# A change to a kernel

A Trainium2 kernel in raw Bass. Each change is traced through the code before it is run; then its result is given, and at the end why.

## The inputs

The reference program's inputs, by name, type and shape:

~~~text
x: float32 [4, 512, 256]
ctx_1024: float32 [4, 1601, 256]
mask_SxS2_ik0: int32 [512, 1601]
g_xattn: float32 [1]
g_ffn: float32 [1]
L0_xattn_Wq: float32 [256, 256]
L0_xattn_bq: float32 [256]
L0_xattn_Wk: float32 [256, 256]
L0_xattn_bk: float32 [256]
L0_xattn_Wv: float32 [256, 256]
L0_xattn_bv: float32 [256]
L0_xattn_Wo: float32 [256, 256]
L0_xattn_bo: float32 [256]
L0_ffn_W1: float32 [1024, 256]
L0_ffn_b1: float32 [1024]
L0_ffn_W2: float32 [256, 1024]
L0_ffn_b2: float32 [256]
~~~

## The kernel

This version passes the check below. Parts that the changes do not touch are left out, as marked.

~~~python
from contextlib import ExitStack
import concourse.bass as bass
from concourse import mybir
F32 = mybir.dt.float32
F32R = mybir.dt.float32r
BF16 = mybir.dt.bfloat16
I32 = mybir.dt.int32
ALU = mybir.AluOpType
ACT = mybir.ActivationFunctionType
AX = mybir.AxisListType
P = 128
BATCH, TOK, D = 4, 512, 256
KEYS = 1601
FF = 1024
TT = TOK // P
DC = D // P
KT = -(-KEYS // P)
KREM = KEYS - (KT - 1) * P
KEYS2 = KEYS + KEYS % 2
FT = FF // P
NCH = 4
CW = -(-KEYS2 // NCH)
CW += CW % 2
CSTART = [0] + [KEYS2 - (NCH - 1 - c) * (CW - 2) - (CW - 2) for c in range(1, NCH)]
CEND = CSTART[1:] + [KEYS2]
NS = TT * NCH
AHEAD = 2 * NCH
HALF = 2 * 4 * P
EPS = 1e-5
SCALE = 0.25
MASKED = -float(2.0 ** 127)
RSQRT_SEED = 0x5F3759DF
EB = 4
SB = 2
PRO = (["WqT", "WkT", "M", "UC", "X0", "X1", "C0", "C1", "Q0", "Q1"]
       + [f"C{i}" for i in range(2, 8)] + ["S1", "WvT", "Wvo", "bvo"])
PRO_SCORES = {"C3": [0], "C5": [1], "C7": [2, 3], "S1": [4, 5], "WvT": [6, 7]}
SCORE = {n: [f"T{n - AHEAD}"] for n in range(AHEAD, NS)}
KEY = [{0: ["T8"], 1: ["T9"], 2: ["T10"], 3: ["T11"], 4: ["T12"], 5: ["T13"], 6: ["T14"],
        7: ["T15"], 8: ["C0"], 9: ["X0"], 10: ["X1"], 11: ["C1"], 12: ["Q0"]},
       {0: ["Q1"], 1: ["C2", "O0"], 2: ["C3"], 3: ["N0"], 4: ["C4"], 5: ["C5", "N1"], 6: ["C6"],
        7: ["C7", "N2"], 9: ["N3"], 10: ["Y0"]}]
TAIL = ["H0", "O1", "H1", "N4", "H2", "F0", "N5", "H3", "F1", "N6", "Y1", "F2", "N7", "H4",
        "F3", "H5", "H6", "F4", "H7", "F5", "F6", "F7"]
FIRST_SCORE = {13: ["A0", "A1"]}
FIRST_KEY = [{5: ["A2", "A3"], 9: ["S2"]}, {2: ["B0", "B1"], 5: ["B2", "B3", "O0"]}]
def uses(first, last):
    def keep(names):
        return [u for u in names if not (last and u[0] in "XQCN") and not (first and u == "O0")]
    plan = {"score": {n: SCORE[n] + (FIRST_SCORE.get(n, []) if first else []) for n in SCORE}}
    plan["key"] = [{k: keep(KEY[h].get(k, [])) + (FIRST_KEY[h].get(k, []) if first else [])
                    for k in range(KT)} for h in range(2)]
    plan["tail"] = [u for u in TAIL if not (last and u[0] == "N")]
    order = sum(plan["score"].values(), [])
    for h in range(2):
        order += sum(plan["key"][h].values(), [])
    order += plan["tail"]
    return plan, [u for u in order if u[0] not in "NF"]
FIRST_PLAN, FIRST = uses(True, False)
MID_PLAN, MID = uses(False, False)
LAST_PLAN, LAST = uses(False, True)
ALONE = ("O", "W", "U", "b", "S", "A", "B")
def by_act(name):
    return name == "Wvo" or name[0] not in ALONE
class Batch:
    def __init__(self, b):
        self.b = b
        self.first = isinstance(b, int) and b == 0
        self.last = isinstance(b, int) and b == BATCH - 1
        self.plan, self.order = ((FIRST_PLAN, FIRST) if self.first else
                                 (LAST_PLAN, LAST) if self.last else (MID_PLAN, MID))
    def base(self, order_len, first_len, pro_len):
        if self.first:
            return pro_len
        return (self.b - 1) * order_len + (pro_len + first_len)
    def use(self, name):
        return self.base(len(MID), len(FIRST), len(PRO)) + self.order.index(name)
    def bank(self, name):
        at = 0 if self.first else len(FIRST)
        return (len(PRO) + at + self.order.index(name)) % EB
    def hi(self, name):
        n = [sum(map(by_act, o)) for o in (MID, FIRST, PRO)]
        return self.base(*n) + sum(map(by_act, self.order[:self.order.index(name)]))
assert len(MID) % EB == 0 and NS % SB == 0
def pro_hi(name):
    return sum(map(by_act, PRO[:PRO.index(name)]))
LN_STEPS = 2 + 3 + 3 * 3
ROW_STEPS = 2
GAIN_STEPS = 3
BODY_STEPS = 3 * LN_STEPS + ROW_STEPS + GAIN_STEPS
def build(nc, x, ctx_in, mask, g_x, g_f, Wq, bq, Wk, bk, Wv, bv, Wo, bo, W1, b1, W2, b2, out):
    with ExitStack() as stack:
        def sb(name, shape, dt):
            return stack.enter_context(nc.sbuf_tensor(name, shape, dt))
        def sem(name):
            return stack.enter_context(nc.semaphore(name))
        place = [(nc.sbuf_base + 31) // 32 * 32]
        def region(name, shape, dt):
            n = 1
            for s in shape[1:]:
                n *= s
            at = place[0]
            place[0] += (n * (2 if dt == BF16 else 4) + 31) // 32 * 32
            return nc.alloc_sbuf_tensor_at(name, shape, dt, offset=at), at
        def alias(name, shape, dt, at):
            return nc.alloc_sbuf_tensor_at(name, shape, dt, offset=at)
        pt_hi, pt_at = region("pt_hi", [P, KT, TOK], F32R)
        pt_lo, pt_lo_at = region("pt_lo", [P, KT, TOK], F32R)
        c_hi, _ = region("c_hi", [P, KT, D], F32R)
        c_lo, _ = region("c_lo", [P, KT, D], F32R)
        cT_hi, _ = region("cT_hi", [P, DC, KEYS2], F32R)
        cT_lo, _ = region("cT_lo", [P, DC, KEYS2], F32R)
        raw, _ = region("raw", [P, KT, D], F32)
        probs, _ = region("probs", [P, 2, KEYS], F32)
        mbias, _ = region("mbias", [P, TT, KEYS], BF16)
        qT_hi, _ = region("qT_hi", [P, DC, TOK], F32R)
# ... lines 117 to 130 left out
        U, _ = region("U", [P, D], F32)
# ... lines 132 to 168 left out
        w1raw = alias("w1raw", [P, FT, D], F32, hid_at)
        w2raw = alias("w2raw", [P, DC, FF], F32, hid_at)
        s_ps = [stack.enter_context(nc.psum_tensor(f"s_ps{i}", [P, 512], F32)) for i in range(SB)]
        e_ps = [stack.enter_context(nc.psum_tensor(f"e_ps{i}", [P, 512], F32)) for i in range(EB)]
        acc = [stack.enter_context(nc.psum_tensor(f"acc{i}", [P, 512], F32)) for i in range(2)]
        e_full, e_hi, e_free = sem("e_full"), sem("e_hi"), sem("e_free")
        s_full, s_biased, s_masked = sem("s_full"), sem("s_biased"), sem("s_masked")
        max_ready, exp_done = sem("max_ready"), sem("exp_done")
# ... lines 177 to 185 left out
        mask_ready = sem("mask_ready")
        w1_loaded, w2_loaded, gate_ready = sem("w1_loaded"), sem("w2_loaded"), sem("gate_ready")
        const_ready, ident_zero = sem("const_ready"), sem("ident_zero")
        tern_minus, tern_sum, tern = sem("tern_minus"), sem("tern_sum"), sem("tern")
# ... lines 190 to 196 left out
        def of(ap, b, pat):
            return ap[bass.ds(b, 1)].rearrange(pat)
        def f32(ap):
            return ap.bitcast(F32)
        def key_tiles(piece):
            return slice(4 * piece, min(4 * piece + 4, KT)), P if piece < 3 else KREM
        def weight_half(h):
            if h < 2:
                return w1raw[:, 4 * h:4 * h + 4, :], tmp[:].rearrange("p (f d) -> p f d", d=D)
            return (w2raw[:, :, (h - 2) * 512:(h - 1) * 512],
                    tmp[:].rearrange("p (c f) -> p c f", c=DC))
        block = stack.enter_context(nc.Block())
        @block.sync
        def _(sp):
            def load_x(dst, b, done):
                sp.dma_start(dst[:], of(xv, b, "b p t d -> (b p) t d")).then_inc(done, 16)
            def load_context(b):
                sp.dma_start(raw[:, 0:KT - 1, :],
                             of(cfull, b, "b p t d -> (b p) t d")).then_inc(raw_loaded, 16)
                sp.dma_start(raw[0:KREM, KT - 1, :],
                             of(crem, b, "b p d -> (b p) d")).then_inc(raw_loaded, 16)
            def load_weight(i, w, done):
                sp.dma_start(wraw[:, i, :, :], w.rearrange("(c p) n -> p c n", p=P)
                             ).then_inc(done, 16)
            def load_column(dst, src, done):
                sp.dma_start(dst[:], src.rearrange("(c p) -> p c", p=P),
                             allow_slow_non_contiguous=True).then_inc(done, 16)
            load_weight(0, Wq, qk_loaded)
            load_weight(1, Wk, qk_loaded)
            load_x(xl, 0, xl_loaded)
            load_column(bkc, bk, qk_bias_loaded)
            load_column(bqc, bq, qk_bias_loaded)
            load_context(0)
            for t in range(TT):
                sp.dma_start(mask_i[:, t, :], mask[t * P:(t + 1) * P, :]
                             ).then_inc(mask_loaded[t], 16)
                if t == 1:
                    for i, g in enumerate((g_x, g_f)):
                        sp.dma_start(graw[:, i:i + 1], g.partition_broadcast(P)
                                     ).then_inc(bias_loaded, 16)
                    load_column(bvc, bv, bias_loaded)
                    load_weight(2, Wv, vo_loaded)
                    load_weight(3, Wo, vo_loaded)
                    for dst, src in ((tb1, bo), (tb2, b2)):
                        sp.dma_start(dst[:], src.partition_broadcast(P)).then_inc(bias_loaded, 16)
                    load_column(b1c, b1, bias_loaded)
                if t == 2:
                    sp.dma_start(w1raw[:], W1.rearrange("(t p) d -> p t d", p=P)
                                 ).then_inc(w1_loaded, 16)
            def batch(b):
                at = Batch(b)
                if not at.last:
                    if at.first:
                        sp.wait_ge(r_ready, 1)
                    else:
                        sp.wait_ge(e_full, at.base(len(MID), len(FIRST), len(PRO)))
                    load_x(xl, b + 1, xl_loaded)
                if not at.first:
                    sp.wait_ge(out_stored, b * (16 * 2))
                load_x(xr, b, xr_loaded)
                if at.first:
                    sp.wait_ge(e_full, at.use("A3") + 1)
                    sp.dma_start(w2raw[:], W2.rearrange("(c p) f -> p c f", p=P)
                                 ).then_inc(w2_loaded, 16)
                if not at.last:
                    sp.wait_ge(c_split, 4 * b + 4)
                    if at.first:
                        sp.wait_ge(e_full, len(PRO))
                    load_context(b + 1)
                for h in range(2):
                    sp.wait_ge(y_taken, b * TT + 2 * h + 2)
                    sp.dma_start(of(ov, b, "b p t d -> (b p) t d")[:, 2 * h:2 * h + 2, :],
                                 xr[:, 2 * h:2 * h + 2, :]).then_inc(out_stored, 16)
            batch(0)
            with sp.Fori(1, BATCH - 1) as b:
                batch(b)
            batch(BATCH - 1)
            sp.wait_ge(out_stored, BATCH * 2 * 16)
        @block.gpsimd
        def _(pool):
            nc.gpsimd.memset(ident[:], 0.0).then_inc(ident_zero, 1)
            nc.gpsimd.memset(ones[:], 1.0).then_inc(const_ready, 1)
            nc.gpsimd.memset(pgate[:], 0.0).then_inc(const_ready, 1)
            nc.gpsimd.memset(f32(cT_hi[:, :, KEYS:KEYS2]), 0.0).then_inc(const_ready, 1)
            nc.gpsimd.memset(f32(cT_lo[:, :, KEYS:KEYS2]), 0.0).then_inc(const_ready, 1)
            pool.wait_ge(ident_zero, 1)
            nc.gpsimd.affine_select(out=ident[:], in_=ident[:], compare_op=ALU.not_equal, fill=1.0,
                                    base=0, pattern=[[-1, P]],
                                    channel_multiplier=1).then_inc(const_ready, 1)
            pool.wait_ge(const_ready, 5)
            def split_context(b):
                for piece in range(4):
                    k, n = key_tiles(piece)
                    pool.wait_ge(c_hi_ready, 4 * b + (piece + 1))
                    nc.gpsimd.tensor_tensor(c_lo[0:n, k, :], raw[0:n, k, :], f32(c_hi[0:n, k, :]),
                                            ALU.subtract).then_inc(c_split, 1)
            def ternarise(half):
                w, t = weight_half(half)
                pool.wait_ge(tern_minus, half + 1)
                nc.gpsimd.tensor_tensor(t, t, w, ALU.add).then_inc(tern_sum, 1)
                pool.wait_ge(tern_sum, half + 1)
                nc.gpsimd.tensor_tensor(w, w, t, ALU.subtract).then_inc(tern, 1)
            def batch(b):
                at = Batch(b)
                split_context(b)
                if at.first:
                    for half in range(4):
                        ternarise(half)
                pool.wait_ge(e_free, PRO.index("bvo") + 1)
                pool.wait_ge(xr_loaded, 16 * b + 16)
                for t in range(TT):
                    ins = nc.gpsimd.tensor_tensor(xr[:, t, :], xr[:, t, :], tb1[:], ALU.add)
                ins.then_inc(xb_ready, 1)
                for h in range(2):
                    pool.wait_ge(xn2_ready, 2 * b + (h + 1))
                    for t in range(2 * h, 2 * h + 2):
                        ins = nc.gpsimd.tensor_tensor(xr[:, t, :], xr[:, t, :], tb2[:], ALU.add)
                    ins.then_inc(x1b_ready, 1)
            pool.wait_ge(raw_loaded, 32)
            for piece in range(4):
                k, n = key_tiles(piece)
                nc.gpsimd.tensor_copy(c_hi[0:n, k, :], raw[0:n, k, :]).then_inc(c_hi_ready, 1)
            batch(0)
            with pool.Fori(1, BATCH - 1) as b:
                batch(b)
            batch(BATCH - 1)
        @block.tensor
        def _(pe):
            def begin(count, name, bank):
                if isinstance(count, int) and count < EB:
                    return e_ps[bank]
                pe.wait_ge(e_free, count + (1 - EB))
                return e_ps[bank]
            def turn(out_, in_, n):
                return nc.tensor.transpose(out_, in_, ident[0:n, 0:n])
            def split_product(ps, parts, start, stop):
                for i, (l, r) in enumerate(parts):
                    ins = nc.tensor.matmul(ps, l, r, start=start and i == 0,
                                           stop=stop and i == len(parts) - 1)
                return ins
            def scores(b, n):
                t, c = divmod(n, NCH)
                if not (isinstance(b, int) and b == 0 and n < SB):
                    pe.wait_ge(s_masked, b * NS + (n - SB + 1))
                if t == 0:
                    g = min((CEND[c] - 1) // 512, 3)
                    if isinstance(b, int) and b == 0:
                        pe.wait_ge(e_free, max(PRO.index(f"C{2 * g + 1}"), PRO.index("Q1")) + 1)
                        pe.wait_ge(const_ready, 5)
                    else:
                        pe.wait_ge(e_free, Batch(b - 1).use(f"C{2 * g + 1}") + 1)
                parts = []
                for d in range(DC):
                    q = slice(t * P, (t + 1) * P)
                    k = slice(CSTART[c], CEND[c])
                    parts += [(qT_hi[:, d, q], cT_hi[:, d, k]), (qT_lo[:, d, q], cT_hi[:, d, k]),
                              (qT_hi[:, d, q], cT_lo[:, d, k])]
                split_product(s_ps[c % SB][:, 0:CEND[c] - CSTART[c]], parts, True, True
                              ).then_inc(s_full, 1)
            def exchange(count, name, bank, b):
                kind, i = name[0], int(name[1:]) if name[1:].isdigit() else 0
                ps = begin(count, name, bank)
                if kind == "T":
                    t, c = divmod(i, 4)
                    pe.wait_ge(exp_done, 2 * TT * b + (2 * t + c // 2 + 1))
                    for j, k in enumerate(range(4 * c, min(4 * c + 4, KT))):
                        n = min(P, KEYS - k * P)
                        ins = turn(ps[0:n, j * P:(j + 1) * P],
                                   probs[:, t % 2, k * P:k * P + n], P)
                elif kind == "X":
                    pe.wait_ge(xn_ready, b + 1)
                    for t in range(TT):
                        ins = turn(ps[:, t * P:(t + 1) * P], xl[:, t, i * P:(i + 1) * P], P)
                elif kind == "Y":
                    pe.wait_ge(xn2_ready, 2 * b + (i + 1))
                    for d in range(DC):
                        for j in range(2):
                            ins = turn(ps[:, (2 * d + j) * P:(2 * d + j + 1) * P],
                                       xn2[:, 2 * i + j, d * P:(d + 1) * P], P)
                elif kind == "C":
                    g, d = divmod(i, DC)
                    pe.wait_ge(raw_loaded, 32 * b + 32)
                    for j, k in enumerate(range(4 * g, min(4 * g + 4, KT))):
                        n = min(P, KEYS - k * P)
                        ins = turn(ps[:, j * P:j * P + n], raw[0:n, k, d * P:(d + 1) * P], n)
                elif kind == "Q":
                    if isinstance(b, int) and b == 0:
                        pe.wait_ge(e_free, PRO.index("X1") + 1)
                    else:
                        pe.wait_ge(e_free, Batch(b - 1).use("X1") + 1)
                    parts = []
                    for d in range(DC):
# ... lines 389 to 392 left out
                elif kind == "O":
                    pe.wait_ge(attn_split, 2 * b + (i + 1))
                    for j in range(2):
                        q = slice((2 * i + j) * P, (2 * i + j + 1) * P)
# ... lines 397 to 402 left out
                elif kind == "H":
                    h, g = divmod(i, 4)
                    if g == 0:
                        pe.wait_ge(e_free, Batch(b).use(f"Y{h}") + 1)
                    q = slice(2 * h * P, 2 * (h + 1) * P)
                    for j in range(2):
# ... lines 409 to 413 left out
                elif name in ("WqT", "WkT", "WvT"):
                    w = ("WqT", "WkT", "WvT").index(name)
                    pe.wait_ge(vo_loaded if w == 2 else qk_loaded, 32)
                    for e in range(DC):
                        for r in range(DC):
                            ins = turn(ps[:, e * D + r * P:e * D + (r + 1) * P],
                                       wraw[:, w, r, e * P:(e + 1) * P], P)
                elif name in ("M", "Wvo"):
                    pe.wait_ge(e_free, count)
                    w = 0 if name == "M" else 2
                    for r in range(DC):
# ... lines 425 to 429 left out
                elif name == "UC":
                    pe.wait_ge(rep_ready, 1)
                    for col, w, left, right in (
                            (0, D, lambda e: rep[:, 0, e, :], lambda e: wT[:, 0, e, :]),
# ... lines 434 to 439 left out
                elif name == "bvo":
                    pe.wait_ge(rep_ready, 2)
                    for e in range(DC):
                        ins = nc.tensor.matmul(ps[:, 0:D], rep[:, 1, e, :], wraw[:, 3, e, :],
                                               start=e == 0, stop=e == DC - 1)
                elif kind == "S":
                    pe.wait_ge(wsum_ready, i)
                    ins = nc.tensor.matmul(ps[:, 0:1], ones[:], wsum[:], start=True, stop=True)
                elif kind == "A":
                    pe.wait_ge(tern, i // 2 + 1)
                    for f in range(4):
                        ins = turn(ps[:, f * P:(f + 1) * P],
                                   w1raw[:, 4 * (i // 2) + f, (i % 2) * P:(i % 2 + 1) * P], P)
                elif kind == "B":
                    pe.wait_ge(tern, 2 + i // 2 + 1)
                    for f in range(2):
                        for d in range(DC):
                            at = (2 * i + f) * P
                            ins = turn(ps[:, f * D + d * P:f * D + (d + 1) * P],
                                       w2raw[:, d, at:at + P], P)
                ins.then_inc(e_full, 1)
            def prologue():
                pe.wait_ge(const_ready, 5)
                for i, name in enumerate(PRO):
                    exchange(i, name, i % EB, 0)
                    for n in PRO_SCORES.get(name, []):
                        scores(0, n)
            def one(at, name):
                b = at.b + 1 if name[0] in "XQC" else at.b
                exchange(at.use(name), name, at.bank(name), b)
            def attend(at, h):
                if not at.first:
                    pe.wait_ge(y_taken, (at.b - 1) * TT + (2 * h + 2))
                q = slice(2 * h * P, 2 * (h + 1) * P)
                for k in range(KT):
                    if k % 4 == 0:
                        pe.wait_ge(c_split, 4 * at.b + (k // 4 + 1))
                        pe.wait_ge(e_free, at.use(f"T{8 * h + 4 + k // 4}") + 1)
                    n = min(P, KEYS - k * P)
                    for d in range(DC):
# ... lines 480 to 483 left out
                        for i, (l, r) in enumerate(parts):
                            ins = nc.tensor.matmul(acc[h][:, d * D:(d + 1) * D], l, r,
                                                   start=k == 0 and d == 0 and i == 0,
                                                   stop=k == KT - 1 and d == DC - 1 and i == 2,
                                                   skip_group_check=True)
                    if k == KT - 1:
                        ins.then_inc(pv_full, 1)
                    for name in at.plan["key"][h][k]:
                        step(at, name)
            def step(at, name):
                if name[0] == "N":
                    scores(at.b + 1, int(name[1:]))
                elif name[0] == "F":
                    second_product(at, int(name[1:]))
                else:
                    one(at, name)
            def second_product(at, i):
                h, g = divmod(i, 4)
                pe.wait_ge(e_free, at.use(f"H{i}") + 1)
                for f in (2 * g, 2 * g + 1):
                    for t in (2 * h, 2 * h + 1):
                        q = slice(t * P, (t + 1) * P)
                        for j, part in enumerate((pt_hi, pt_lo)):
                            ins = nc.tensor.matmul(acc[h][:, (t % 2) * D:(t % 2 + 1) * D],
                                                   part[:, f, q], w2T[:, f, :],
                                                   start=f == 0 and t % 2 == 0 and j == 0,
                                                   stop=f == FT - 1 and t % 2 == 1 and j == 1,
                                                   skip_group_check=True)
                if g == 3:
                    ins.then_inc(y_full, 1)
            def batch(b):
                at = Batch(b)
                for n in range(AHEAD, NS):
                    for name in at.plan["score"][n]:
                        one(at, name)
                    scores(b, n)
                attend(at, 0)
                attend(at, 1)
                for name in at.plan["tail"]:
                    step(at, name)
            prologue()
            batch(0)
            with pe.Fori(1, BATCH - 1) as b:
                batch(b)
            batch(BATCH - 1)
# ... lines 529 to 551 left out
        def psum_view(bank, rows, width, parts):
            v = e_ps[bank][0:rows, 0:width]
            return v.rearrange("p (a n) -> p a n", a=parts) if parts > 1 else v
        @block.scalar
        def _(act):
            def high(count, name, bank, b):
                (dst, _), rows, pick, width, parts = shape_of(name)
                act.wait_ge(e_full, count + 1)
                bias, scale = 0.0, 1.0
                if name[0] == "Q":
                    i = int(name[1])
                    bias = uc[:, 1 + i:2 + i]
                if name == "M":
                    scale = SCALE
                nc.scalar.activation(pick(dst), psum_view(bank, rows, width, parts),
                                     ACT.Identity, bias=bias, scale=scale).then_inc(e_hi, 1)
            def one(at, name):
                if not by_act(name):
                    return
                b = at.b + 1 if name[0] in "XQC" else at.b
                high(at.use(name), name, at.bank(name), b)
            def add_r(b, n):
                t, c = divmod(n, NCH)
                if n == 0:
                    act.wait_ge(r_ready, b + 1)
                act.wait_ge(s_full, b * NS + (n + 1))
                w = CEND[c] - CSTART[c]
                nc.scalar.activation(s_ps[c % SB][:, 0:w], s_ps[c % SB][:, 0:w], ACT.Identity,
                                     bias=r_now[:, t:t + 1]).then_inc(s_biased, 1)
            def exps(b, t, h):
                if h == 0:
                    act.wait_ge(max_ready, b * TT + (t + 1))
                v = probs[:, t % 2, 0:HALF] if h == 0 else probs[:, t % 2, HALF:KEYS]
                nc.scalar.activation(v, v, ACT.Exp, bias=nmax[:, t:t + 1],
                                     accum_out=sums[:, t, h:h + 1]).then_inc(exp_done, 1)
            def context_high(b, piece):
                if piece == 0:
                    act.wait_ge(raw_loaded, 32 * b + 32)
                k, n = key_tiles(piece)
                nc.scalar.activation(c_hi[0:n, k, :], raw[0:n, k, :],
                                     ACT.Identity).then_inc(c_hi_ready, 1)
            def sum_of_w1():
                act.wait_ge(w1_loaded, 16)
                nc.scalar.activation(w1abs[:], w1raw[:], ACT.Abs,
                                     accum_out=wsum[:]).then_inc(wsum_ready, 1)
            def attention_high(b, h):
                act.wait_ge(pv_full, 2 * b + (h + 1))
                nc.scalar.activation(pt_hi[:, FT:FT + DC, 2 * h * P:2 * (h + 1) * P],
                                     acc[h][:].rearrange("p (d q) -> p d q", d=DC),
                                     ACT.Identity).then_inc(attn_hi, 1)
            def hidden(at, i):
                name = f"H{i}"
                act.wait_ge(e_full, at.use(name) + 1)
                if i >= 4:
                    act.wait_ge(e_free, at.use(f"H{i - 4}") + 1)
                for j in range(2):
                    f = 2 * (i % 4) + j
                    ins = nc.scalar.activation(hid[:, i % 4, j * D:(j + 1) * D],
                                               e_ps[at.bank(name)][:, j * D:(j + 1) * D],
                                               ACT.Gelu, bias=b1c[:, f:f + 1])
                ins.then_inc(e_hi, 1)
            def batch(b):
                at = Batch(b)
                exps(b, 1, 0)
                exps(b, 1, 1)
                if at.first:
                    act.wait_ge(mask_ready, TT)
                for n in range(AHEAD, NS):
                    for name in at.plan["score"][n]:
                        one(at, name)
                    add_r(b, n)
                    if n == AHEAD + NCH:
                        exps(b, 2, 0)
                    if n == AHEAD + NCH + 1:
                        exps(b, 2, 1)
                for h in range(2):
                    for k in range(KT):
                        if h == 0 and k in (1, 3):
                            exps(b, 3, k // 2)
                        for name in at.plan["key"][h][k]:
                            step(at, name)
                        if h == 1 and k == 0:
                            attention_high(b, 0)
                        if h == 1 and k in (10, 11) and not at.last:
                            exps(b + 1, 0, k - 10)
                attention_high(b, 1)
                for name in at.plan["tail"]:
                    step(at, name)
                    if name in ("H0", "H1", "H2", "H3") and not at.last:
                        context_high(b + 1, int(name[1:]))
            def step(at, name):
                if name[0] == "N":
                    add_r(at.b + 1, int(name[1:]))
                elif name[0] == "H":
                    hidden(at, int(name[1:]))
                elif name[0] != "F":
                    one(at, name)
            for i, name in enumerate(PRO):
                if name == "Q0":
                    act.wait_ge(e_free, PRO.index("UC") + 1)
                if by_act(name):
                    high(i, name, i % EB, 0)
                for n in PRO_SCORES.get(name, []):
                    add_r(0, n)
                    if n == 1:
                        sum_of_w1()
                    if n == NCH:
                        exps(0, 0, 0)
                        exps(0, 0, 1)
                if name == "WvT":
                    act.wait_ge(bias_loaded, 6 * 16)
                    nc.scalar.activation(tg[:], graw[:], ACT.Tanh).then_inc(gate_ready, 1)
            batch(0)
            with act.Fori(1, BATCH - 1) as b:
                batch(b)
            batch(BATCH - 1)
        @block.vector
        def _(dve):
            step = {"base": 0, "n": 0}
            def link(ins):
                step["n"] += 1
                ins.then_inc(dve_step, 1)
                dve.wait_ge(dve_step, step["base"] + step["n"])
            def pin(i):
                nc.vector.memset(gate[:, i:i + 1], 0.0)
            def low(count, hi_count, name, bank, b):
# ... lines 678 to 686 left out
                else:
                    ins = nc.vector.tensor_tensor(pick(dlo), ps, hi, ALU.subtract)
                ins.then_inc(e_free, 1)
            def take(count, name, bank):
                kind, i = name[0], int(name[1:]) if name[1:].isdigit() else 0
                dve.wait_ge(e_full, count + 1)
                ps = e_ps[bank]
                if name in ("WqT", "WkT", "WvT"):
                    w = ("WqT", "WkT", "WvT").index(name)
                    ins = nc.vector.tensor_copy(
                        wT[:, w, :, :], ps[:].rearrange("p (e r) -> p e r", e=DC))
# ... lines 698 to 705 left out
                elif kind == "S":
                    link(nc.vector.tensor_scalar(wsum[:], ps[:, 0:1], 1.0 / (FF * D), 1e-8,
                                                 ALU.mult, ALU.max))
                    nc.vector.tensor_scalar(thr[:, 0:1], wsum[:], 0.5, None, ALU.mult)
                    ins = nc.vector.tensor_scalar(thr[:, 1:2], wsum[:], -0.5, None, ALU.mult)
# ... lines 711 to 713 left out
                elif kind == "B":
                    ins = nc.vector.tensor_copy(w2T[:, 2 * i:2 * i + 2, :],
                                                ps[:].rearrange("p (f d) -> p f d", f=2))
                ins.then_inc(e_free, 1)
            def one(at, name):
                if by_act(name):
                    b = at.b + 1 if name[0] in "XQC" else at.b
                    low(at.use(name), at.hi(name), name, at.bank(name), b)
                else:
                    take(at.use(name), name, at.bank(name))
            def mask_scores(b, n):
                t, c = divmod(n, NCH)
# ... lines 726 to 729 left out
                nc.vector.tensor_tensor_reduce(probs[:, t % 2, k], s_ps[c % SB][:, 0:w], mbias[:, t, k],
                                               1.0, MASKED, ALU.add, ALU.max,
                                               cmax[:, t % 2, c:c + 1]).then_inc(s_masked, 1)
                if c == NCH - 1:
                    dve.wait_ge(s_masked, b * NS + (n + 1))
                    nc.vector.tensor_reduce(nmax[:, t:t + 1], cmax[:, t % 2, :], AX.X, ALU.max,
                                            negate=True).then_inc(max_ready, 1)
            def tile_stats(src, t):
                return nc.vector.bn_stats(stats[:, t, :], src[:, t, :])
            def ln_aggregate(src, first, end):
                pin(NS if src is xl else NS + 1 + first // 2)
                for t in range(first, end):
                    ins = nc.vector.bn_aggr(mv[:, t, :], stats[:, t, :])
                link(ins)
            def ln_stats(src, first=0, end=TT):
                for t in range(first, end):
                    ins = tile_stats(src, t)
                link(ins)
                ln_aggregate(src, first, end)
            def ln_seed():
                link(nc.vector.tensor_scalar(var[:], mv[:, :, 1], EPS, None, ALU.add))
                nc.vector.tensor_scalar(nhalf[:], var[:], -0.5, None, ALU.mult)
                link(nc.vector.tensor_scalar(rt[:].bitcast(I32), var[:].bitcast(I32), 1, None,
                                             ALU.logical_shift_right))
                link(nc.vector.tensor_scalar(rs[:].bitcast(I32), rt[:].bitcast(I32), -1.0,
                                             float(RSQRT_SEED), ALU.mult, ALU.add))
            def ln_newton():
                link(nc.vector.tensor_tensor(rt[:], rs[:], rs[:], ALU.mult))
                link(nc.vector.tensor_tensor(rt[:], rt[:], nhalf[:], ALU.mult))
                link(nc.vector.scalar_tensor_tensor(out=rs[:], in0=rt[:], scalar=1.5, in1=rs[:],
                                                    op0=ALU.add, op1=ALU.mult))
            def ln_apply(src, dst, done, first=0, end=TT):
                for t in range(first, end):
                    ins = nc.vector.tensor_scalar(dst[:, t, :], src[:, t, :], mv[:, t, 0:1],
                                                  rs[:, t:t + 1], ALU.subtract, ALU.mult)
                ins.then_inc(done, 1)
            def row_terms(b):
                dve.wait_ge(xn_ready, b + 1)
                pin(NS + 5)
                for t in range(TT):
                    ins = nc.vector.tensor_tensor_reduce(junk[:, t % 2, :], xl[:, t, :], U[:],
                                                         SCALE, uc[:, 0:1], ALU.mult, ALU.add,
                                                         r_next[:, t:t + 1])
                    if t % 2:
                        link(ins)
                        pin(NS + 3 + t // 2)
            def publish_r():
                nc.vector.tensor_copy(r_now[:], r_next[:]).then_inc(r_ready, 1)
            def rows_gain(b):
                dve.wait_ge(exp_done, 2 * TT * b + 2 * TT)
                link(nc.vector.tensor_tensor(tot[:], sums[:, :, 0], sums[:, :, 1], ALU.add))
                link(nc.vector.reciprocal(rec[:], tot[:]))
                link(nc.vector.tensor_scalar(gain[:], rec[:], tg[:, 0:1], None, ALU.mult))
            def attended(at, i):
                name = f"O{i}"
                if i == 0:
                    dve.wait_ge(xb_ready, at.b + 1)
                dve.wait_ge(e_full, at.use(name) + 1)
                for j in range(2):
                    t = 2 * i + j
                    ins = nc.vector.scalar_tensor_tensor(
                        out=xr[:, t, :], in0=e_ps[at.bank(name)][:, j * D:(j + 1) * D],
                        scalar=gain[:, t:t + 1], in1=xr[:, t, :], op0=ALU.mult, op1=ALU.add)
                ins.then_inc(e_free, 1)
            def mask_to_bias(t):
                dve.wait_ge(mask_loaded[t], 16)
                nc.vector.tensor_scalar(mbias[:, t, :], mask_i[:, t, :], 0, MASKED, ALU.is_equal,
                                        ALU.mult).then_inc(mask_ready, 1)
            def sum_of_w2():
                dve.wait_ge(w2_loaded, 16)
                nc.vector.tensor_reduce(wsum[:], w2raw[:], AX.XY, ALU.add,
                                        apply_absolute_value=True).then_inc(wsum_ready, 1)
            def half_ternary(h):
                w, t = weight_half(h)
                if h % 2 == 0:
                    dve.wait_ge(e_free, (PRO.index("S1") if h == 0 else Batch(0).use("S2")) + 1)
                if h > 0:
                    dve.wait_ge(tern, h)
                link(nc.vector.tensor_scalar(t, w, thr[:, 0:1], None, ALU.is_gt))
                nc.vector.scalar_tensor_tensor(out=t, in0=w, scalar=thr[:, 1:2], in1=t,
                                               op0=ALU.is_lt, op1=ALU.subtract
                                               ).then_inc(tern_minus, 1)
            def replicate(i, column):
                for e in range(DC):
                    ins = nc.vector.tensor_scalar(rep[:, i, e, :], ones[:], column[:, e:e + 1],
                                                  None, ALU.mult)
                ins.then_inc(rep_ready, 1)
            for i, name in enumerate(PRO):
# ... lines 818 to 831 left out
                if name == "C1":
                    dve.wait_ge(e_free, PRO.index("UC") + 1)
                    row_terms(0)
                    publish_r()
                if name == "Q1":
                    mask_to_bias(0)
                for n in PRO_SCORES.get(name, []):
# ... lines 839 to 848 left out
            pro_steps = step["n"]
            def attention_low(b, h):
                q = slice(2 * h * P, 2 * (h + 1) * P)
                dve.wait_ge(attn_hi, 2 * b + (h + 1))
                nc.vector.tensor_tensor(pt_lo[:, FT:FT + DC, q],
                                        acc[h][:].rearrange("p (d q) -> p d q", d=DC),
                                        f32(pt_hi[:, FT:FT + DC, q]),
                                        ALU.subtract).then_inc(attn_split, 1)
            def hidden_parts(at, i):
                h, g = divmod(i, 4)
                src = hid[:, i % 4, :].rearrange("p (f q) -> p f q", f=2)
                dst = (slice(None), slice(2 * g, 2 * g + 2), slice(2 * h * P, 2 * (h + 1) * P))
                dve.wait_ge(e_hi, at.hi(f"H{i}") + 1)
                nc.vector.tensor_copy(pt_hi[dst], src).then_inc(h_hi, 1)
                dve.wait_ge(h_hi, at.b * 8 + (i + 1))
                nc.vector.tensor_tensor(pt_lo[dst], src, f32(pt_hi[dst]),
                                        ALU.subtract).then_inc(e_free, 1)
            def store_ready(at, h):
                dve.wait_ge(x1b_ready, 2 * at.b + (h + 1))
                dve.wait_ge(y_full, 2 * at.b + (h + 1))
                for t in (2 * h, 2 * h + 1):
                    nc.vector.scalar_tensor_tensor(
                        out=xr[:, t, :], in0=acc[h][:, (t % 2) * D:(t % 2 + 1) * D],
                        scalar=tg[:, 1:2], in1=xr[:, t, :], op0=ALU.mult,
                        op1=ALU.add).then_inc(y_taken, 1)
            def step_of(at, name):
                kind, i = name[0], int(name[1:])
                if kind == "N":
                    mask_scores(at.b + 1, i)
                elif kind == "H":
                    hidden_parts(at, i)
                elif kind == "O":
                    attended(at, i)
                elif kind != "F":
                    one(at, name)
                    if name == "Q1":
                        publish_r()
                elif i % 4 == 3:
                    store_ready(at, i // 4)
            def second_ln(at, h):
                def begin():
                    dve.wait_ge(e_free, at.use(f"O{h}") + 1)
                    ln_stats(xr, 2 * h, 2 * h + 2)
                def middle():
                    ln_seed()
                    ln_newton()
                def rest():
                    ln_newton()
                    ln_newton()
                    ln_apply(xr, xn2, xn2_ready, 2 * h, 2 * h + 2)
                return [begin, middle, rest]
            def batch(b, base):
                at = Batch(b)
                step["base"], step["n"] = base, 0
                ln = {} if at.last else {
                    10: lambda: (dve.wait_ge(xl_loaded, 16 * b + 32), tile_stats(xl, 0)),
                    11: lambda: tile_stats(xl, 1), 12: lambda: tile_stats(xl, 2),
                    13: lambda: link(tile_stats(xl, 3)), 14: lambda: ln_aggregate(xl, 0, TT),
                    15: ln_seed, NS: ln_newton, NS + 1: ln_newton, NS + 2: ln_newton,
                    NS + 4: lambda: ln_apply(xl, xl, xn_ready),
                    NS + 10: lambda: row_terms(b + 1)}
                for n in range(AHEAD, NS):
                    for name in at.plan["score"][n]:
                        one(at, name)
                    if at.first and n % NCH == 0:
                        dve.wait_ge(mask_ready, n // NCH + 1)
                    mask_scores(b, n)
                    if at.first and n in (AHEAD, AHEAD + 4):
                        half_ternary((n - AHEAD) // 4)
                    if n in ln:
                        ln[n]()
                for k in range(KT):
                    for name in at.plan["key"][0][k]:
                        one(at, name)
                        if name == "S2":
                            half_ternary(2)
                    if NS + k in ln:
                        ln[NS + k]()
                    if at.first and k == 11:
                        half_ternary(3)
                    if at.first and k == 8:
                        sum_of_w2()
                rows_gain(b)
                pieces = second_ln(at, 0)
                pieces_at = (6, 7, 8) if at.first else (2, 3, 5)
                for k in range(KT):
                    for name in at.plan["key"][1][k]:
                        step_of(at, name)
                    if k == 0:
                        attention_low(b, 0)
                    if k in pieces_at:
                        pieces[pieces_at.index(k)]()
                attention_low(b, 1)
                pieces = second_ln(at, 1)
                pieces_at = {"O1": (0,), "H1": (1,), "H2" if at.last else "N4": (2,)}
                for name in at.plan["tail"]:
                    step_of(at, name)
                    for p in pieces_at.get(name, ()):
                        pieces[p]()
                return step["n"]
            n0 = batch(0, pro_steps)
            with dve.Fori(1, BATCH - 1) as b:
                n1 = batch(b, (b - 1) * BODY_STEPS + (pro_steps + n0))
            assert n1 == BODY_STEPS, n1
            batch(BATCH - 1, (BATCH - 2) * BODY_STEPS + pro_steps + n0)
_INS = ['x', 'ctx_1024', 'mask_SxS2_ik0', 'g_xattn', 'g_ffn', 'L0_xattn_Wq', 'L0_xattn_bq',
        'L0_xattn_Wk', 'L0_xattn_bk', 'L0_xattn_Wv', 'L0_xattn_bv', 'L0_xattn_Wo', 'L0_xattn_bo',
        'L0_ffn_W1', 'L0_ffn_b1', 'L0_ffn_W2', 'L0_ffn_b2']
def kernel(**inputs):
    import numpy as _np
    import concourse.bacc as _bacc
    from concourse import mybir as _mybir
    from concourse.bass_utils import run_bass_kernel_spmd as _run
    nc = _bacc.Bacc("TRN2", target_bir_lowering=False, num_devices=1)
    arrays, args = {}, []
    for name in _INS:
        a = _np.ascontiguousarray(inputs[name])
        arrays[f"in_{name}_dram"] = a
        args.append(nc.dram_tensor(f"in_{name}_dram", a.shape, _mybir.dt.from_np(a.dtype),
                                   kind="ExternalInput").ap())
    args.append(nc.dram_tensor("out_dram", (BATCH, TOK, D), _mybir.dt.float32,
                               kind="ExternalOutput").ap())
    build(nc, *args)
    r = _run(nc, [arrays], core_ids=[0])
    return r.results[0]["out_dram"]
~~~

## The check

Each version is built for the chip and then run in the instruction-level simulator with its race detector on. The run must end, and the outputs must be finite and agree with the reference within bounds. A version can fail by a data race, a semaphore race, a deadlock, NaN or inf, wrong values, a read of memory that it has not written, or a refusal by the build. The simulator fills memory that was never written with NaN and refuses most reads of bytes that still belong to an earlier tile. The race detector takes semaphore waits and drains, with what follows from them, as order. Queue order serves between TensorE's matmuls and transposes, except in the row-tile case below; on another engine it does not order a compute instruction's write after an earlier compute instruction's read, whatever the distance. It also counts as data races, when nothing orders them, two engines on one PSUM bank and 32-partition quadrant, reads included; two matmuls from different row tiles of one tiling mode into one bank and quadrant; and two Pool instructions in which different Q7 cores both read or both write the same 16 partitions, the cores being counted from each operand's start partition. A wait on an engine's compute instruction covers its earlier compute instructions. Most reads of SBUF or PSUM bytes last written under another tensor's name are refused, padding included.

## Change 1, to the kernel above

~~~diff
--- before.py
+++ after.py
@@ -40,17 +40,19 @@
         7: ["T15"], 8: ["C0"], 9: ["X0"], 10: ["X1"], 11: ["C1"], 12: ["Q0"]},
        {0: ["Q1"], 1: ["C2", "O0"], 2: ["C3"], 3: ["N0"], 4: ["C4"], 5: ["C5", "N1"], 6: ["C6"],
         7: ["C7", "N2"], 9: ["N3"], 10: ["Y0"]}]
-TAIL = ["H0", "O1", "H1", "N4", "H2", "F0", "N5", "H3", "F1", "N6", "Y1", "F2", "N7", "H4",
+TAIL = ["H0", "H1", "O1", "N4", "H2", "F0", "N5", "H3", "F1", "N6", "Y1", "F2", "N7", "H4",
         "F3", "H5", "H6", "F4", "H7", "F5", "F6", "F7"]
+LAST_TAIL = ["H0", "O1", "H1", "H2", "H3", "Y1", "F0", "F1", "H4", "F2", "H5", "F3", "H6", "F4",
+             "H7", "F5", "F6", "F7"]
 FIRST_SCORE = {13: ["A0", "A1"]}
-FIRST_KEY = [{5: ["A2", "A3"], 9: ["S2"]}, {2: ["B0", "B1"], 5: ["B2", "B3", "O0"]}]
+FIRST_KEY = [{0: ["A2", "A3"], 9: ["S2"]}, {2: ["B0", "B1"], 5: ["B2", "B3", "O0"]}]
 def uses(first, last):
     def keep(names):
         return [u for u in names if not (last and u[0] in "XQCN") and not (first and u == "O0")]
     plan = {"score": {n: SCORE[n] + (FIRST_SCORE.get(n, []) if first else []) for n in SCORE}}
     plan["key"] = [{k: keep(KEY[h].get(k, [])) + (FIRST_KEY[h].get(k, []) if first else [])
                     for k in range(KT)} for h in range(2)]
-    plan["tail"] = [u for u in TAIL if not (last and u[0] == "N")]
+    plan["tail"] = LAST_TAIL if last else TAIL
     order = sum(plan["score"].values(), [])
     for h in range(2):
         order += sum(plan["key"][h].values(), [])
@@ -254,15 +256,15 @@
                 if not at.first:
                     sp.wait_ge(out_stored, b * (16 * 2))
                 load_x(xr, b, xr_loaded)
-                if at.first:
-                    sp.wait_ge(e_full, at.use("A3") + 1)
-                    sp.dma_start(w2raw[:], W2.rearrange("(c p) f -> p c f", p=P)
-                                 ).then_inc(w2_loaded, 16)
                 if not at.last:
                     sp.wait_ge(c_split, 4 * b + 4)
                     if at.first:
                         sp.wait_ge(e_full, len(PRO))
                     load_context(b + 1)
+                if at.first:
+                    sp.wait_ge(e_full, at.use("A3") + 1)
+                    sp.dma_start(w2raw[:], W2.rearrange("(c p) f -> p c f", p=P)
+                                 ).then_inc(w2_loaded, 16)
                 for h in range(2):
                     sp.wait_ge(y_taken, b * TT + 2 * h + 2)
                     sp.dma_start(of(ov, b, "b p t d -> (b p) t d")[:, 2 * h:2 * h + 2, :],
@@ -628,10 +630,10 @@
                     for k in range(KT):
                         if h == 0 and k in (1, 3):
                             exps(b, 3, k // 2)
+                        if h == 1 and k == 0:
+                            attention_high(b, 0)
                         for name in at.plan["key"][h][k]:
                             step(at, name)
-                        if h == 1 and k == 0:
-                            attention_high(b, 0)
                         if h == 1 and k in (10, 11) and not at.last:
                             exps(b + 1, 0, k - 10)
                 attention_high(b, 1)
@@ -932,15 +934,15 @@
                 pieces = second_ln(at, 0)
                 pieces_at = (6, 7, 8) if at.first else (2, 3, 5)
                 for k in range(KT):
+                    if k == 0:
+                        attention_low(b, 0)
                     for name in at.plan["key"][1][k]:
                         step_of(at, name)
-                    if k == 0:
-                        attention_low(b, 0)
                     if k in pieces_at:
                         pieces[pieces_at.index(k)]()
                 attention_low(b, 1)
                 pieces = second_ln(at, 1)
-                pieces_at = {"O1": (0,), "H1": (1,), "H2" if at.last else "N4": (2,)}
+                pieces_at = {"O1": (0, 1, 2)} if at.last else {"O1": (0,), "N4": (1,), "H2": (2,)}
                 for name in at.plan["tail"]:
                     step_of(at, name)
                     for p in pieces_at.get(name, ()):
~~~

### Trace

1. The hunks in order.
 - `TAIL` swaps O1 and H1. `LAST_TAIL` is new, with H2, H3, Y1 ahead of F0.
 - `FIRST_KEY` moves A2, A3 from k=5 to k=0 (w1raw, tern).
 - `uses` picks the tail list.
 - SP puts load_context(1) ahead of the w2raw load (raw, raw_loaded, w2_loaded).
 - ACT and DVE move attention_high/attention_low(b, 0) ahead of Q1 (acc[0], pt_hi/pt_lo slots 8..9).
 - DVE changes where second_ln(1) runs.

2. Counts. The swap leaves len(FIRST) and len(MID) unchanged, so the MID assert and the bases hold. LAST_TAIL holds H0..H7, O1, Y1 and F0..F7 once each, the same set as the filtered old tail. `use`, `bank` and `hi` all come from the same order list, and PE, ACT and DVE walk the same plan, so e_full, e_hi and e_free still agree.

3. Can the e_ps ring deadlock in the middle tail? The uses run C6, C7, Y0, H0, H1, O1, H2, H3, Y1. `pe.wait_ge(e_free, count + (1 - EB))` makes H1 need C6 freed, O1 need C7, H2 need Y0. O1 needs attn_split 2b+2, given by attention_low(b, 1) before DVE's tail. H1 needs nothing from O1. No cycle.

4. ACT now runs context_high(b+1, 1) after H1, without having passed O1. Does c_hi still have readers? attention_high(b, 1) earlier waits `pv_full, 2 * b + (h + 1)`, issued with attend(1)'s last matmul; TensorE matmuls complete in order, so both halves' c_hi/c_lo reads are over. Pool's old c_hi read is covered by c_split 4b+4 ahead of the reload that raw_loaded reports.

5. H1 writes hid slot 1, then pt_hi/pt_lo slots 2..3, columns 0:256. Attend(0) readers finished before pv_full; O1 reads slots 8..9, columns 256:512. Disjoint.

6. Last tail ring: H0, O1, H1, H2, H3, Y1, H4, H5, H6, H7. H4 needs H1 freed, H7 needs Y1. Y1 waits xn2_ready 2b+2, given by DVE during O1, before its H1. F3 needs H3 and signals y_full; DVE's store_ready follows H5, which PE issues before F3. F0 into acc[0] waits e_free of H0, which follows attention_low. ACT's H4 waits for H0's release. All these advance.

7. Does second_ln with its pieces together or moved lose an order? The Trainium skill's VectorE page says the DRAIN does not make a same-engine read after write safe. `begin` waits e_free of O1 before reading xr, and every statistic to scalar step uses `link`. rs was read by ln_apply of half 0; the seed's rewrite comes after the links in begin, which cover it. Middle tail: begin at O1, middle at N4, rest at H2, before PE's Y1. H2's hidden_parts touches neither rs nor nhalf. The link total per body is unchanged, so the BODY_STEPS assert holds.

8. A2, A3 at k=0 wait `tern, i // 2 + 1` = 2. Half 1's tern_minus is issued by DVE at n=12, and Pool finishes it with no wait on later work. Ring: T8, A2, A3, T9; T9 needs T7 freed. DVE takes A2, A3 at k=0 too, and ACT skips them. The take of A is left out, so its destination is not judged; A0 and A1 are already taken at n=13.

9. SP: load_context(1) waits c_split 4 and e_full len(PRO). Raw's readers in batch 0 are the C transposes and Pool's copy and subtraction, all covered. Waits on raw_loaded 32 have been passed by then; the next value is 64 for the full pair. The region raw keeps no address, so no alias is made from it. c_split 4 precedes ternarise, so SP is not held by A3 in a circle. w2raw still waits for A3, and tern 2 before A2 covers DVE's and Pool's use of w1raw. sum_of_w2 at k=8 waits w2_loaded; its value depends on SP passing A3, issued at k=0.

10. attention_high(b, 0) before Q1: pv_full 2b+1 is issued at h=0, k=12, before Q0, which ACT has already handled. ACT therefore cannot wait on Q1. DVE's attention_low waits attn_hi, which serialises the two engines on bank acc[0]; PE is writing acc[1], another bank. Pt slots 8..9, columns 0:256, have no live reader after pv_full. Q1's qT writes still follow its own e_full.

11. Partly hidden are low, mask_scores, exchange, attend, shape_of and take; nothing printed makes them depend on the moved places. The riskiest new access is context_high(b+1, 1) writing c_hi ahead of O1, closed by ACT's `act.wait_ge(pv_full, 2 * b + (h + 1))`. Forecast: the version should pass.

Verdict before the run: it passes the check (chance of passing: 90 in 100).

### Result

The version failed with a data race.

~~~text
RaceCondition: Single-core race (core 0)
READ(qT_hi_58) without proper synchronization with prior op WRITE(qT_hi_58) which is Activation instruction #139, but this READ is only synchronized with Activation instructions through #138.
Prior Instruction I-2847 : ACT Activation wait:S[e_full]>=R[Activation_tmp_2844] out=[dt.float32r@qT_hi_58_set+512:[[1024, 128], [1, 512]]] in=[dt.float32@e_ps2_set:[[512, 128], [1, 512]], dt.float32@uc_81_set+2:[[3, 128], [1, 1]], 1, 0] func=ActivationFunctionType.Identity  update:S[e_hi]++1
Current Instruction I-1637 :  PE Matmult out=[dt.float32@s_ps0_set:[[512, 128], [1, 402]]] in=[dt.float32r@cT_hi_53_set+1602:[[3204, 128], [1, 402]], dt.float32r@qT_hi_58_set+512:[[1024, 128], [1, 128]]] start_tensor_calc=False stop_tensor_calc=False tile_size=(128, 128) tile_position=(0, 0) 
~~~

## Trying a fix

The PE read takes `qT_hi` from +512 (d=1, rows of tile 0) and `cT_hi` from +1602, 402 wide: N0, score 0 of the next batch. ACT #139 writes 512 elements at +512 with bias `uc` +2: Q1. For N0, `scores` waits only for C1, which precedes Q1 in the ring. In the loop's order Q0, Q1, C2, O0, C3, the ring wait before C3 reaches only Q0. O0's wait on `attn_split` used to cover Q1, because `attention_high` and `attention_low` followed it; moving both ahead of Q1 removed that. In batch 0, B1's ring wait still reaches Q1. N0 needs Q1's release itself; stating it in `scores` keeps the moved calls. N1 to N3 wait for C3, C5, C7, all after Q1.

~~~diff
--- before.py
+++ after.py
@@ -347,5 +347,6 @@
                         pe.wait_ge(const_ready, 5)
                     else:
-                        pe.wait_ge(e_free, Batch(b - 1).use(f"C{2 * g + 1}") + 1)
+                        need = "Q1" if g == 0 else f"C{2 * g + 1}"
+                        pe.wait_ge(e_free, Batch(b - 1).use(need) + 1)
                 parts = []
                 for d in range(DC):
~~~

DVE releases Q1 in ring order, after both parts of qT are likely written, so N0's wait covers Q0, Q1, C0 and C1. PE issues Q1 at k=0 and N0 at k=3, and neither ACT nor DVE needs N0 before releasing Q1, so no circle forms. No semaphore count changes. The remaining risk is a second order lost by the moved A2, A3, O1 or tail pieces and hidden by this race; the printed waits show none. Chance of passing: 88 in 100.

The patched version passed the check.

The run confirms that N0's wait for Q1 closes the race and that the check finds no second fault behind it; the patched version was not run on a chip. It cures the fault and keeps every moved line; N0 can no longer start before Q1's release, which it needs anyway. "`scores` waits only for C1" holds for `e_free` alone: N0 also passes `pe.wait_ge(s_masked, b * NS + (n - SB + 1))`. That `low` releases Q1 after both parts rests on left-out lines.

## Why change 1 failed

The deciding rule, that a read on one engine needs a semaphore path from the write on another, is the check's. The Trainium skill's architecture page also calls unsynchronised access between engines a real hazard, so a chip could read stale or half-written qT (not run). Before the change, that path ran through `attn_split`, a signal about other data.

The trace in hindsight. Step 10 went wrong. It closed on "Q1's qT writes still follow its own e_full", which orders the writer after its own input and says nothing of the readers. The printed `scores` names Q1 only in the batch 0 branch, `PRO.index("Q1")`; the `else` branch of the failing version does not. Listing what `attn_split` had covered before the move would have shown that gap.

The trace also never ran the ring for the start of the second half of a middle batch, where the count before N0 stops one use short of Q1.

Step 11 fails for the same reason. The `attn_split` wait in the printed O branch of `exchange` depends on the moved `attention_low`, and N0 had relied on it. The riskiest access was N0's read of qT and not the write to c_hi, so the forecast was wrong. The ring counts in steps 3, 6 and 8 hold on recount.

To carry over. When a semaphore's producer is moved ahead of other work on its engine, list every earlier instruction that its waits used to cover, and check that each later access that must follow them, a read of what they wrote or a write over what they used, is still ordered after them in first, middle and last trips, by its own wait or by another path.
